# A change to a kernel

A Trainium2 kernel in raw Bass. Each change is traced through the code before it is run; then its result is given, and at the end why.

## The inputs

From the reference program:

~~~python
kernel_name = 'mk_gnn_resnorm_d1_gnn_r32_c02805'
_drawn_inputs = setup_inputs
def setup_inputs(seed: int=0):
    np.random.seed(seed)
    _w = jnp.asarray
    def _rec_inputs():
        import jax
        import jax.numpy as jnp
        _gk = jax.random.key(seed)
        x = -0.0005121 + 1.001 * jax.random.normal(jax.random.fold_in(_gk, 1), (50000, 64), jnp.float32)
        src = jax.random.randint(jax.random.fold_in(_gk, 2), (50000,), 0, 50000, jnp.int32)
        dst = jnp.minimum((50000 * jax.random.uniform(jax.random.fold_in(_gk, 3), (50000,)) ** 2.0).astype(jnp.int32), 49999)
        _o = jnp.argsort(dst, stable=True)
        src = src[_o]
        dst = dst[_o]
        edge_attr_64 = 0.000189758 + 1.00013 * jax.random.normal(jax.random.fold_in(_gk, 11), (50000, 64), jnp.float32)
        return (x, src, dst, edge_attr_64)
    x, src, dst, edge_attr_64 = _rec_inputs()
    def _L0_gnn_setup():
        import jax, jax.numpy as jnp
        import numpy as np
        N = 50000
        E = 25000
        D_IN = 64
        D_HID = 128
        EPS = 1e-07
        LN_EPS = 1e-05
        def _layer_norm(h, g, b):
            mu = jnp.mean(h, axis=-1, keepdims=True)
            var = jnp.mean((h - mu) ** 2, axis=-1, keepdims=True)
            return (h - mu) * jax.lax.rsqrt(var + LN_EPS) * g + b
        key = jax.random.key(seed)
        ks = jax.random.split(key, 10)
        x = jax.random.normal(ks[0], (N, D_IN), dtype=jnp.float32)
        edge_index = jax.random.randint(ks[1], (2, E), 0, N, dtype=jnp.int32)
        edge_attr = jax.random.normal(ks[2], (E, D_IN), dtype=jnp.float32)
        s1 = 1.0 / np.sqrt(D_IN)
        s2 = 1.0 / np.sqrt(D_HID)
        W1 = jax.random.uniform(ks[3], (D_HID, D_IN), jnp.float32, -s1, s1)
        b1 = jax.random.uniform(ks[4], (D_HID,), jnp.float32, -s1, s1)
        g1 = jnp.ones((D_HID,), jnp.float32)
        be1 = jnp.zeros((D_HID,), jnp.float32)
        W2 = jax.random.uniform(ks[5], (D_IN, D_HID), jnp.float32, -s2, s2)
        b2 = jax.random.uniform(ks[6], (D_IN,), jnp.float32, -s2, s2)
        return {'x': x, 'edge_index': edge_index, 'edge_attr': edge_attr, 'W1': W1, 'b1': b1, 'g1': g1, 'be1': be1, 'W2': W2, 'b2': b2}
    _L0_gnn_all = _L0_gnn_setup()
    _L0_gnn_in = {k: v for k, v in _L0_gnn_all.items() if k in ('W1', 'b1', 'g1', 'be1', 'W2', 'b2')}
    del _L0_gnn_all
    return {'x': x, 'src': src, 'dst': dst, 'edge_attr_64': edge_attr_64, 'L0_gnn_W1': _L0_gnn_in['W1'], 'L0_gnn_b1': _L0_gnn_in['b1'], 'L0_gnn_g1': _L0_gnn_in['g1'], 'L0_gnn_be1': _L0_gnn_in['be1'], 'L0_gnn_W2': _L0_gnn_in['W2'], 'L0_gnn_b2': _L0_gnn_in['b2']}
def setup_inputs(seed=0):
    import zlib
    import numpy as np
    out = dict(_drawn_inputs(seed))
    spreads = {'L0_gnn_g1': (1.0, 0.2), 'L0_gnn_be1': (0.0, 0.1)}
    factors = {}
    for name, (base, spread) in spreads.items():
        noise = np.random.default_rng([zlib.crc32(name.encode()), seed]).standard_normal(out[name].shape)
        drawn = base * np.exp(spread * noise) if base else spread * noise
        out[name] = jnp.asarray(drawn.astype(out[name].dtype))
    for name, factor in factors.items():
        out[name] = (out[name] * factor).astype(out[name].dtype)
    return out
~~~

## The kernel

This version passes the check below. Parts that the changes do not touch are left out, as marked.

~~~python
from contextlib import ExitStack
import concourse.bass as bass
from concourse import mybir
P = 128
C = 64
G = 4
GROUP = P * G
EPS = 1e-07
LN_EPS = 1e-05
NEVER = 1e30
ALU = mybir.AluOpType
ACT = mybir.ActivationFunctionType
F32 = mybir.dt.float32
BF16 = mybir.dt.bfloat16
I32 = mybir.dt.int32
AX_X = mybir.AxisListType.X
class Step:
    def __init__(self, turn, place, ring):
        self.turn = turn + place // ring
        self.slot = place % ring
        self.j = self.turn * ring + self.slot
        self.known = isinstance(turn, int)
class Slot:
    def __init__(self, turn, place, ring, steps):
        self.turn, self.place, self.ring, self.steps = turn, place, ring, steps
    def step(self, off):
        s = Step(self.turn, self.place + off, self.ring)
        if s.known and not 0 <= s.j < self.steps:
            return None
        return s
def pipeline(engine, body, steps, ring, before, after):
    lo = -(-(after + 2) // ring)
    hi = (steps - before - 1) // ring
    for i in range(-before, lo * ring):
        body(Slot(i // ring, i % ring, ring, steps))
    with engine.Fori(lo, hi) as turn:
        for place in range(ring):
            body(Slot(turn, place, ring, steps))
    for i in range(hi * ring, steps + after):
        body(Slot(i // ring, i % ring, ring, steps))
def wait(engine, sem, n):
    if isinstance(n, int) and n <= 0:
        return
    engine.wait_ge(sem, n)
def gnn_resnorm(nc, x, src, dst, edge_attr, W1, b1, g1, be1, W2, b2, out):
    N = x.shape[0]
    E = src.shape[0]
    F = W1.shape[0]
    assert x.shape[1] == C and F == P
    HALF = -(-E // (2 * GROUP)) * GROUP
    NI = HALF // GROUP
    TILES = HALF // P
    TG = TILES // 2
    NB = -(-N // GROUP)
    NC = NB * G
# ... lines 56 to 62 stand in the diff
    mask_dram = nc.dram_tensor("mask_dram", (4, HALF), BF16, kind="Internal").ap()
    seg_rows = nc.dram_tensor("seg_rows", (2 * HALF + 2, C), F32, kind="Internal").ap()
    with ExitStack() as ctx:
        def sb(name, shape, dt=F32):
            return ctx.enter_context(nc.sbuf_tensor(name, shape, dt))
        def sem(name):
            return ctx.enter_context(nc.semaphore(name))
        psum = ctx.enter_context(nc.psum_tensor("psum", [P, 8, 512], F32))
        ramp = sb("ramp", [P, P])
        ident = sb("ident", [P, P])
        minus_ident = sb("minus_ident", [P, P])
        center = sb("center", [P, P])
        mean_w = sb("mean_w", [P, P])
        ones = sb("ones", [P, P])
        before_w = sb("before_w", [P, P])
        node_ramp = sb("node_ramp", [P, P])
        col_ramp = sb("col_ramp", [P, NC])
        node_ids = sb("node_ids", [P, P], BF16)
        col_ids = sb("col_ids", [P, NC], BF16)
        raw = sb("raw", [P, 3, 4, P], I32)
        rawf = sb("rawf", [P, 3, 4, P])
        src_idx = sb("src_idx", [P, TILES, 2], I32)
        dst_f = sb("dst_f", [P, TILES, 2])
# ... lines 86 to 92 stand in the diff
        pick = sb("pick", [4, 2, P], BF16)
        mid_i = sb("mid_i", [P, 2], I32)
        mid_f = sb("mid_f", [P, 2])
        mid_cnt = sb("mid_cnt", [P, 4])
        mid_int = sb("mid_int", [P, 4], I32)
        w1_in = sb("w1_in", [P, 2, C])
        w2_in = sb("w2_in", [C, P])
        vecs = sb("vecs", [P, 3])
# ... lines 101 to 103 left out
        b2_row = sb("b2_row", [1, G, C])
        b2_rest = sb("b2_rest", [1, 2, G, C])
        b2_part = sb("b2_part", [1, 3, G, C], BF16)
# ... lines 107 to 115 stand in the diff
        e_exp = sb("e_exp", [P, 2, GROUP])
        c_exp = sb("c_exp", [P, 2, GROUP])
        e_msg = sb("e_msg", [P, 2, GROUP])
# ... lines 119 to 126 stand in the diff
        upto = sb("upto", [P, NB, G])
        block_n = sb("block_n", [P, NB])
        block_end = sb("block_end", [P, NB])
        block_0 = sb("block_0", [P, NB])
        some = sb("some", [P, NB, G])
        last_edge = sb("last_edge", [P, NB, G], I32)
# ... lines 133 to 144 left out
        z_log = sb("z_log", [P, 2, G])
        z_inv = sb("z_inv", [P, 2, G])
# ... lines 147 to 153 stand in the diff
        masks_made = sem("masks_made")
        masks_out = sem("masks_out")
        masks_here = sem("masks_here")
        idx_turned = sem("idx_turned")
        idx_made = sem("idx_made")
        w_turned = sem("w_turned")
# ... lines 160 to 170 stand in the diff
        maxed = sem("maxed")
        carried = sem("carried")
        drop_made = sem("drop_made")
        below_made = sem("below_made")
        c_made = sem("c_made")
        e_made = sem("e_made")
# ... lines 177 to 179 left out
        snapped = sem("snapped")
        log_made = sem("log_made")
        inv_made = sem("inv_made")
# ... lines 183 to 190 stand in the diff
        m_act = sem("m_act")
        merged_stored = sem("merged_stored")
        p_dve = sem("p_dve")
        p_pe = sem("p_pe")
# ... lines 195 to 216 left out
        out_stored = [sem(f"out_stored{i}") for i in range(R)]
        idx_ps = psum[:, 0:2, 0:4 * TG].rearrange("p a (g t) -> p a g t", g=4)
        w_ps = psum[:, 3, :]
        msg_ps = psum[:, 0:2, :]
        same_ps = psum[:, 2, :]
        drop_ps = psum[:, 3:5, :]
        back_ps = psum[:, 5, :]
        count_ps = psum[:, 6, 0:NC]
        small_ps = psum[:, 7, :]
# ... lines 226 to 229 left out
        def edge_rows(table, half, j):
            return table[bass.ds(j * GROUP + half * HALF, GROUP), :].rearrange("(k p) c -> p k c", p=P)
# ... lines 232 to 294 stand in the diff
            for q in range(2):
                for h in range(2):
# ... lines 297 to 299 left out
            sp.dma_start(masks[:, :], mask_dram).then_inc(masks_here, 16)
            sp.wait_ge(idx_made, 1)
# ... lines 302 to 312 stand in the diff
                        sp.dma_start(e_sum[:, s.slot, :, 0, :], edge_rows(edge_attr, 0, s.j)).then_inc(attr_here[s.slot], 16)
                        sp.dma_start(e_sum[:, s.slot, 0:full, 1, :], edge_attr[e0:e0 + full * P, :].rearrange(
                            "(k p) c -> p k c", p=P)).then_inc(attr_here[s.slot], 16)
                        sp.dma_start(e_sum[0:more, s.slot, full, 1, :], edge_attr[e0 + full * P:E, :]).then_inc(
                            attr_here[s.slot], 16)
                    else:
# ... lines 319 to 338 stand in the diff
                if s:
                    wait(sp, o_summed, s.j - 3)
                    sp.dma_start(last_slot[:, s.slot % 4, :], last_edge[:, bass.ds(s.j, 1), :].rearrange(
# ... lines 342 to 360 left out
        def _(pool):
# ... lines 362 to 372 left out
            pool.wait_ge(pads_set, 1)
            nc.gpsimd.memset(snap[:, :, :], 0.0).then_inc(zero_set, 1)
# ... lines 375 to 393 stand in the diff
                if s:
                    pool.wait_ge(last_here[s.slot], 16 * s.turn + 16)
                    wait(pool, o_summed, s.j - 3)
                    pool.sem_inc(gathers_open, 1)
                    for k in range(G):
                        nc.gpsimd.indirect_dma_start(
                            out=agg[:, s.slot % 4, k, :], out_offset=None, in_=seg_rows,
                            in_offset=bass.IndirectOffsetOnAxis(ap=last_slot[:, s.slot % 4, k:k + 1], axis=0),
# ... lines 402 to 404 left out
        def _(dve):
            v = nc.vector
            steps = [0]
            def then(ins, last=True):
                steps[0] += 1
                ins.then_inc(prep, 1)
                if last:
                    dve.wait_ge(prep, steps[0])
            dve.wait_ge(ramps_made, 6)
            then(v.memset(ones[:, :], 1.0), last=False)
# ... lines 415 to 420 stand in the diff
            then(v.tensor_copy(node_ids[:, :], node_ramp[:, :]), last=False)
            then(v.tensor_copy(col_ids[:, :], col_ramp[:, :]))
            for a in range(2):
                for h in range(2):
                    then(v.tensor_copy(pick[:, a, h * C:(h + 1) * C],
                                       ident[0:4, 2 * a + h:2 * a + h + 1].broadcast_to((4, C))), last=False)
# ... lines 427 to 437 stand in the diff
                return t[:, :, :].rearrange("p (g t) h -> p h g t", g=2)
            def idx(a):
                return idx_ps[:, a, :, :].rearrange("p (h g) t -> p h g t", h=2)
            for h in range(2):
                then(v.tensor_copy(by_tile(src_idx)[:, h], idx(0)[:, h]), last=False)
# ... lines 443 to 453 stand in the diff
            dve.wait_ge(idx_made, 1)
            then(v.tensor_tensor(mid_cnt[:, 1:2], mid_f[:, 0:1], mid_f[:, 1:2], ALU.is_equal))
# ... lines 456 to 473 left out
            then(v.tensor_tensor(b2_rest[:, 1], b2_rest[:, 0], b2_part[:, 1], ALU.subtract))
# ... lines 475 to 549 stand in the diff
            v.tensor_copy(mrg[:, 0:3], snap[:, bass.ds(turn_of, 1), :].rearrange("p a q -> p (a q)")).then_inc(m_dve, 1)
            dve.wait_ge(m_pe, 1)
            v.tensor_copy(mrg[0:C, 3:6], small_ps[0:C, 8:11]).then_inc(m_dve, 1)
# ... lines 553 to 560 left out
            v.scalar_tensor_tensor(mrg[0:C, 13:15], mrg[0:C, 4:6], mrg[0:C, 10:11], mrg[0:C, 11:13],
                                   ALU.mult, ALU.add).then_inc(m_dve, 1)
            dve.wait_ge(m_dve, 7)
# ... lines 564 to 593 stand in the diff
                    dve.wait_ge(agg_here[s.slot], 64 * s.turn + 64)
                    dve.wait_ge(x_here[s.slot], 16 * s.turn + 16)
                    wait(dve, o_turned, s.j - 1)
                    v.tensor_tensor(o_sum[:, s.slot % 2], agg[:, s.slot % 4], x_in[:, s.slot], ALU.add).then_inc(o_summed, 1)
                s = slot.step(-3)
                if s:
                    dve.wait_ge(hinv_made, s.j + 1)
                    wait(dve, y_made, s.j - 1)
                    v.scalar_tensor_tensor(h_n[:, s.slot % 2].rearrange("p r q n -> p r (q n)"), h_ps[:, s.slot % 4],
                                           b1_c[:, 0:1], inv[:, s.slot % 2], ALU.add, ALU.mult).then_inc(h_scaled, 1)
# ... lines 604 to 615 stand in the diff
                if s:
# ... lines 617 to 632 left out
        def _(pe):
            t = nc.tensor
            pe.wait_ge(consts_made, 1)
            for a in range(2):
# ... lines 637 to 642 stand in the diff
            t.transpose(w_ps[:, P:P + C], w2_in[:, :], ident[0:C, 0:C]).then_inc(w_turned, 1)
            pe.wait_ge(idx_made, 1)
            t.matmul(small_ps[:, 0:1], ones[:, :], mid_cnt[:, 0:1], start=True, stop=True).then_inc(mid_counted, 1)
            pe.wait_ge(w_made, 1)
            pe.wait_ge(masks_here, 16)
# ... lines 648 to 657 stand in the diff
                    t.matmul(same_ps, pick[:, 0, :], masks[:, bass.ds(s.j * GROUP, GROUP)],
                             start=True, stop=True).then_inc(same_spread, 1)
                s = slot.step(0)
                if s:
# ... lines 662 to 695 stand in the diff
            pe.wait_ge(weighed, NI)
            def nodes(slot):
# ... lines 698 to 723 left out
                if s:
                    pe.wait_ge(o_summed, s.j + 1)
                    wait(pe, o_copied, s.j)
                    for q in range(2):
                        ins = t.transpose(ot_ps[:, q * P:(q + 1) * P],
                                          o_sum[:, s.slot % 2, 2 * q:2 * q + 2, :].rearrange("p k c -> p (k c)"), ident[:, :])
                    ins.then_inc(o_turned, 1)
            pipeline(pe, nodes, NB, R, 0, 6)
        @block.scalar
# ... lines 733 to 767 stand in the diff
                    act.wait_ge(h_scaled, s.j + 1)
# ... lines 769 to 804 left out
def kernel(**inputs):
# ... lines 806 to 811 left out
    for name in _INS:
        a = _np.ascontiguousarray(inputs[name])
        arrays[f"in_{name}_dram"] = a
        args.append(nc.dram_tensor(f"in_{name}_dram", a.shape, _mybir.dt.from_np(a.dtype), kind="ExternalInput").ap())
    for i, (shape, dtype) in enumerate(_OUTS):
        dt = _mybir.dt.from_np(_np.dtype(dtype))
        args.append(nc.dram_tensor(f"out_{i}_dram", shape, dt, kind="ExternalOutput").ap())
# ... lines 819 to 822 left out
~~~

## The check

Each version is built for the chip and then run in the instruction-level simulator with its race detector on. The run must end, and the outputs must be finite and agree with the reference within bounds. A version can fail by a data race, a semaphore race, a deadlock, NaN or inf, wrong values, a read of memory that it has not written, or a refusal by the build. The simulator fills memory that was never written with NaN and refuses most reads of bytes that still belong to an earlier tile.

## Change 1, to the kernel above

~~~diff
--- before.py
+++ after.py
@@ -56,7 +56,9 @@
     assert TG <= P and NC % 2 == 0 and NC // 2 <= 256 and NC <= 512 and N < 65535
     ZERO_ROW = 2 * HALF
     SPARE_ROW = 2 * HALF + 1
+    RE = 4
     R = 8
+    EARLY = 2
     MID = HALF
     tail_nodes = (N - (NB - 1) * GROUP) // G
     assert (N - (NB - 1) * GROUP) % G == 0
@@ -86,7 +88,7 @@
         dst_i = sb("dst_i", [P, TILES, 2], I32)
         in_run = sb("in_run", [P, TILES])
         int_a = sb("int_a", [P, TILES, 2], I32)
-        dst_p = sb("dst_p", [P, TILES, 2])
+        minus_p = sb("minus_p", [P, TILES, 2])
         dst_c = sb("dst_c", [P, TILES, 2])
         same_rows = sb("same_rows", [P, 2, 4, P], BF16)
         masks = sb("masks", [4, HALF], BF16)
@@ -107,9 +109,8 @@
         ones_b = sb("ones_b", [1, P], BF16)
         eps_col = sb("eps_col", [P, 2])
         zero_row = sb("zero_row", [2, C])
-        src_slot = sb("src_slot", [P, 2, 2 * G], I32)
-        x_src = sb("x_src", [P, 2, G, 2, C])
-        e_sum = sb("e_sum", [P, 2, G, 2, C])
+        src_slot = sb("src_slot", [P, RE, G, 2], I32)
+        e_sum = sb("e_sum", [P, RE, G, 2, C])
         same_bc = sb("same_bc", [P, 2, GROUP])
         state = sb("state", [P, 2, 3, GROUP + 1])
         below = sb("below", [P, 2, GROUP])
@@ -119,8 +120,10 @@
         log_d = sb("log_d", [P, 2, GROUP])
         quot = sb("quot", [P, 2, GROUP])
         row_out = sb("row_out", [P, 2, G, 2, C])
+        off_p = sb("off_p", [P, 2 * G, P], BF16)
         hot_p = sb("hot_p", [P, 2, 2 * G, P], BF16)
         hot_c = sb("hot_c", [P, 2, 2 * G, NC], BF16)
+        one_col = sb("one_col", [P, 1])
         snap = sb("snap", [P, NI, 3])
         mrg = sb("mrg", [P, 16])
         count = sb("count", [P, NB, G])
@@ -147,7 +150,9 @@
         res = sb("res", [P, 4, G, C])
         pads_set = sem("pads_set")
         ramps_made = sem("ramps_made")
-        loaded = sem("loaded")
+        tiles_loaded = sem("tiles_loaded")
+        weights_loaded = sem("weights_loaded")
+        mask_cut = sem("mask_cut")
         zero_set = sem("zero_set")
         prep = sem("prep")
         consts_made = sem("consts_made")
@@ -160,11 +165,10 @@
         w_made = sem("w_made")
         mid_counted = sem("mid_counted")
         mid_made = sem("mid_made")
-        src_here = [sem(f"src_here{i}") for i in range(2)]
-        attr_here = [sem(f"attr_here{i}") for i in range(2)]
-        gathered = [sem(f"gathered{i}") for i in range(2)]
+        src_here = [sem(f"src_here{i}") for i in range(RE)]
+        attr_here = [sem(f"attr_here{i}") for i in range(RE)]
+        gathered = [sem(f"gathered{i}") for i in range(RE)]
         gathers_open = sem("gathers_open")
-        summed = sem("summed")
         turned = sem("turned")
         same_spread = sem("same_spread")
         same_copied = sem("same_copied")
@@ -183,8 +187,10 @@
         divided = sem("divided")
         turned_back = sem("turned_back")
         rows_made = sem("rows_made")
-        rows_stored = [sem(f"rows_stored{i}") for i in range(2)]
-        hot_made = sem("hot_made")
+        rows_stored = [sem(f"rows_stored{i}") for i in range(RE)]
+        off_made = sem("off_made")
+        hot_p_made = sem("hot_p_made")
+        hot_c_made = sem("hot_c_made")
         counted = sem("counted")
         m_dve = sem("m_dve")
         m_pe = sem("m_pe")
@@ -232,63 +238,40 @@
         def node_rows(table, j):
             return table[bass.ds(j * GROUP, GROUP), :].rearrange("(p k) c -> p k c", k=G)
         block = ctx.enter_context(nc.Block())
-        full_tiles = E // P
-        rest = E - full_tiles * P
-        groups = []
-        for g in range(4):
-            t0 = g * TG
-            n = max(0, min(TG, full_tiles - t0))
-            groups.append((t0, n, rest if 0 <= full_tiles - t0 < TG else 0))
-        n_loads = 0
-        for t0, n, r in groups:
-            n_loads += 2 * ((n > 0) + (r > 0))
-            n_loads += (1 if t0 in (0, 2 * TG) else 0) + (n > (t0 in (0, 2 * TG))) + (r > 0)
-        n_loads += 2 + 3 + 3 + G
+        full_tiles, rest = divmod(E, P)
+        whole = full_tiles // TG
+        over = full_tiles - whole * TG
+        assert whole == 3
+        def all_rows_stored(engine):
+            for i in range(RE):
+                engine.wait_ge(rows_stored[i], 32 * len(range(i, NI, RE)))
         @block.sync
         def _(sp):
+            def early(j):
+                for half in range(2):
+                    e0 = half * HALF + j * GROUP
+                    sp.dma_start(src_slot[:, j, :, half], src[e0:e0 + GROUP].rearrange("(k p) -> p k", p=P),
+                                 allow_slow_non_contiguous=True).then_inc(src_here[j], 16)
+            def tiles(a, table, shift):
+                if shift:
+                    sp.dma_start(raw[0:1, a, 0, 1:P], table[0:P - 1].rearrange("(t e) -> t e", t=1)).then_inc(tiles_loaded, 16)
+                    sp.dma_start(raw[1:TG, a, 0, :], table[P - 1:TG * P - 1].rearrange("(t e) -> t e", e=P)).then_inc(tiles_loaded, 16)
+                g0 = 1 if shift else 0
+                sp.dma_start(raw[0:TG, a, g0:whole, :], table[g0 * TG * P - shift:whole * TG * P - shift].rearrange(
+                    "(g t e) -> t g e", e=P, t=TG)).then_inc(tiles_loaded, 16)
+                e0 = whole * TG * P - shift
+                sp.dma_start(raw[0:over, a, whole, :], table[e0:e0 + over * P].rearrange(
+                    "(t e) -> t e", e=P)).then_inc(tiles_loaded, 16)
+                e0 += over * P
+                sp.dma_start(raw[over:over + 1, a, whole, 0:rest], table[e0:e0 + rest].rearrange(
+                    "(t e) -> t e", t=1)).then_inc(tiles_loaded, 16)
+            early(0)
             sp.wait_ge(pads_set, 1)
-            n = 0
-            for g, (t0, full, r) in enumerate(groups):
-                for a, table in enumerate((src, dst)):
-                    if full:
-                        sp.dma_start(raw[0:full, a, g, :], table[t0 * P:(t0 + full) * P].rearrange(
-                            "(t e) -> t e", e=P)).then_inc(loaded, 16)
-                        n += 1
-                    if r:
-                        e0 = (t0 + full) * P
-                        sp.dma_start(raw[full:full + 1, a, g, 0:r], table[e0:e0 + r].rearrange(
-                            "(t e) -> t e", t=1)).then_inc(loaded, 16)
-                        n += 1
-                first = 0
-                if t0 in (0, 2 * TG):
-                    e0 = t0 * P
-                    sp.dma_start(raw[0:1, 2, g, 1:P], dst[e0:e0 + P - 1].rearrange("(t e) -> t e", t=1)).then_inc(loaded, 16)
-                    n += 1
-                    first = 1
-                if full > first:
-                    e0 = (t0 + first) * P - 1
-                    sp.dma_start(raw[first:full, 2, g, :], dst[e0:e0 + (full - first) * P].rearrange(
-                        "(t e) -> t e", e=P)).then_inc(loaded, 16)
-                    n += 1
-                if r:
-                    e0 = (t0 + full) * P - 1
-                    sp.dma_start(raw[full:full + 1, 2, g, 0:r], dst[e0:e0 + r].rearrange(
-                        "(t e) -> t e", t=1)).then_inc(loaded, 16)
-                    n += 1
-            for c in range(2):
-                sp.dma_start(mid_i[:, c:c + 1], dst[MID - 1 + c:MID + c].rearrange("(a b) -> a b", a=1).broadcast_to((P, 1))).then_inc(loaded, 16)
-                n += 1
-            for c, v in enumerate((b1, g1, be1)):
-                sp.dma_start(vecs[:, c:c + 1], v.rearrange("(p a) -> p a", a=1)).then_inc(loaded, 16)
-                n += 1
-            sp.dma_start(w1_in[:, 0, :], W1).then_inc(loaded, 16)
-            sp.dma_start(w1_in[:, 1, :], W1).then_inc(loaded, 16)
-            sp.dma_start(w2_in[:, :], W2).then_inc(loaded, 16)
-            n += 3
-            for k in range(G):
-                sp.dma_start(b2_row[:, k, :], b2.rearrange("(a c) -> a c", a=1)).then_inc(loaded, 16)
-                n += 1
-            assert n == n_loads
+            tiles(1, dst, 0)
+            tiles(2, dst, 1)
+            tiles(0, src, 0)
+            for j in range(1, EARLY):
+                early(j)
             sp.wait_ge(zero_set, 1)
             sp.dma_start(seg_rows[ZERO_ROW:ZERO_ROW + 2, :], zero_row[:, :]).then_inc(merged_stored, 16)
             sp.wait_ge(masks_made, 2)
@@ -302,11 +285,14 @@
             def edges(slot):
                 s = slot.step(0)
                 if s:
-                    wait(sp, summed, s.j - 1)
-                    sp.dma_start(src_slot[:, s.slot, :], src_idx[:, bass.ds(s.j * G, G), :].rearrange(
-                        "p k h -> p (k h)")).then_inc(src_here[s.slot], 16)
-                    wait(sp, turned, s.j - 1)
-                    if s.known and s.j == NI - 1:
+                    wait(sp, turned, s.j - RE + 1)
+                    if s.known and s.j < EARLY:
+                        pass
+                    else:
+                        sp.dma_start(src_slot[:, s.slot, :, :], src_idx[:, bass.ds(s.j * G, G), :]).then_inc(src_here[s.slot], 16)
+                    if s.known and s.j < EARLY:
+                        pass
+                    elif s.known and s.j == NI - 1:
                         e0 = HALF + s.j * GROUP
                         full = (E - e0) // P
                         more = E - e0 - full * P
@@ -319,20 +305,13 @@
                         for half in range(2):
                             sp.dma_start(e_sum[:, s.slot, :, half, :], edge_rows(edge_attr, half, s.j)).then_inc(
                                 attr_here[s.slot], 16)
-                s = slot.step(-5)
+                s = slot.step(-7)
                 if s:
                     wait(sp, rows_made, s.j + 1)
                     for half in range(2):
-                        sp.dma_start(edge_rows(seg_rows, half, s.j), row_out[:, s.slot, :, half, :]).then_inc(
+                        sp.dma_start(edge_rows(seg_rows, half, s.j), row_out[:, s.slot % 2, :, half, :]).then_inc(
                             rows_stored[s.slot], 16)
-            pipeline(sp, edges, NI, 2, 0, 5)
-            sp.wait_ge(rows_stored[0], 32 * ((NI + 1) // 2))
-            sp.wait_ge(rows_stored[1], 32 * (NI // 2))
-            sp.wait_ge(m_dve, 9)
-            sp.wait_ge(merged_stored, 16)
-            row = sp.value_load(mid_int[0:1, 3:4], min_val=0, max_val=SPARE_ROW)
-            sp.dma_start(seg_rows[bass.ds(row, 1), :].rearrange("a c -> c a"), mrg[0:C, 15:16],
-                         allow_slow_non_contiguous=True).then_inc(merged_stored, 16)
+            pipeline(sp, edges, NI, RE, 0, 7)
             sp.wait_ge(p_dve, 10)
             def nodes(slot):
                 s = slot.step(0)
@@ -375,19 +354,18 @@
             def edges(slot):
                 s = slot.step(0)
                 if s:
-                    pool.wait_ge(src_here[s.slot], 16 * s.turn + 16)
-                    wait(pool, summed, s.j - 1)
+                    pool.wait_ge(src_here[s.slot], 16 * s.turn + (32 if s.slot < EARLY else 16))
+                    pool.wait_ge(attr_here[s.slot], 32 * s.turn + (48 if s.known and s.j == NI - 1 else 32))
                     pool.sem_inc(gathers_open, 1)
                     for k in range(G):
                         for half in range(2):
-                            n = 2 * k + half
                             nc.gpsimd.indirect_dma_start(
-                                out=x_src[:, s.slot, k, half, :], out_offset=None, in_=x,
-                                in_offset=bass.IndirectOffsetOnAxis(ap=src_slot[:, s.slot, n:n + 1], axis=0),
+                                out=e_sum[:, s.slot, k, half, :], out_offset=None, in_=x,
+                                in_offset=bass.IndirectOffsetOnAxis(ap=src_slot[:, s.slot, k, half:half + 1], axis=0),
+                                compute_op=ALU.add,
                             ).then_inc(gathered[s.slot], 16)
-            pipeline(pool, edges, NI, 2, 0, 0)
-            pool.wait_ge(rows_stored[0], 32 * ((NI + 1) // 2))
-            pool.wait_ge(rows_stored[1], 32 * (NI // 2))
+            pipeline(pool, edges, NI, RE, 0, 0)
+            all_rows_stored(pool)
             pool.wait_ge(merged_stored, 32)
             def nodes(slot):
                 s = slot.step(0)
@@ -415,6 +393,7 @@
             then(v.memset(mean_w[:, :], 1.0 / P), last=False)
             then(v.memset(eps_col[:, 0:1], EPS), last=False)
             then(v.memset(eps_col[:, 1:2], LN_EPS), last=False)
+            then(v.memset(one_col[:, :], 1.0), last=False)
             then(v.memset(state[:, 0, 0, 0:1], 0.0), last=False)
             then(v.tensor_scalar(ident[:, :], ramp[:, :], 0.0, None, ALU.is_equal), last=False)
             then(v.tensor_scalar(before_w[:, :], ramp[:, :], 0.0, None, ALU.is_gt), last=False)
@@ -427,11 +406,13 @@
             then(v.tensor_scalar(minus_ident[:, :], ident[:, :], -1.0, None, ALU.mult), last=False)
             then(v.tensor_scalar(center[:, :], ident[:, :], -1.0 / P, None, ALU.add), last=False)
             dve.wait_ge(prep, steps[0])
-            dve.wait_ge(loaded, 16 * n_loads)
+            dve.wait_ge(tiles_loaded, 176)
             v.tensor_copy(rawf[:, :, :, :], raw[:, :, :, :]).then_inc(consts_made, 1)
             dve.wait_ge(consts_made, 1)
             v.tensor_tensor(same_rows[:, 0], rawf[:, 1], rawf[:, 2], ALU.is_equal).then_inc(masks_made, 1)
             dve.wait_ge(masks_made, 1)
+            v.memset(same_rows[0:1, 0, 2, 0:1], 0.0).then_inc(mask_cut, 1)
+            dve.wait_ge(mask_cut, 1)
             v.tensor_scalar(same_rows[:, 1], same_rows[:, 0], -1.0, NEVER, ALU.add, ALU.mult).then_inc(masks_made, 1)
             dve.wait_ge(idx_turned, 1)
             def by_tile(t):
@@ -443,11 +424,12 @@
                 then(v.tensor_copy(by_tile(dst_f)[:, h], idx(1)[:, h]), last=False)
                 then(v.tensor_copy(by_tile(dst_i)[:, h], idx(1)[:, h]), last=h == 1)
             then(v.tensor_scalar(int_a[:, :, :], dst_i[:, :, :], 2, P - 1, ALU.arith_shift_right, ALU.bitwise_and))
-            then(v.tensor_copy(dst_p[:, :, :], int_a[:, :, :]))
+            then(v.tensor_scalar(minus_p[:, :, :], int_a[:, :, :], -1.0, None, ALU.mult))
             then(v.tensor_scalar(int_a[:, :, :], dst_i[:, :, :], 9, None, ALU.arith_shift_right))
             then(v.tensor_scalar(dst_c[:, :, :], int_a[:, :, :], float(G), float(-(NC // 2)), ALU.mult, ALU.add))
             then(v.tensor_scalar(int_a[:, :, :], dst_i[:, :, :], G - 1, None, ALU.bitwise_and))
             then(v.tensor_tensor(dst_c[:, :, :], dst_c[:, :, :], int_a[:, :, :], ALU.add))
+            dve.wait_ge(weights_loaded, 16 * 12)
             then(v.tensor_copy(mid_f[:, :], mid_i[:, :]))
             then(v.tensor_scalar(in_run[:, :], dst_f[:, :, 1], mid_f[:, 1:2], None, ALU.is_equal))
             v.tensor_reduce(mid_cnt[:, 0:1], in_run[:, :], AX_X, ALU.add).then_inc(idx_made, 1)
@@ -475,75 +457,93 @@
             then(v.tensor_copy(b2_part[:, 2], b2_rest[:, 1]))
             v.tensor_copy(b1_c[:, :], w_ps[:, P + C:P + C + 1]).then_inc(w_made, 1)
             column = dve.value_load(mid_int[0:1, 1:2], min_val=0, max_val=GROUP - 1)
+            def find_last_edges():
+                dve.wait_ge(counted, NI)
+                v.tensor_copy(count[:, :, :], count_ps.rearrange("p (b k) -> p b k", k=G)).then_inc(p_dve, 1)
+                dve.wait_ge(p_dve, 1)
+                v.tensor_copy(upto[:, :, 0], count[:, :, 0]).then_inc(p_dve, 1)
+                for k in range(1, G):
+                    dve.wait_ge(p_dve, k + 1)
+                    v.tensor_tensor(upto[:, :, k], upto[:, :, k - 1], count[:, :, k], ALU.add).then_inc(p_dve, 1)
+                dve.wait_ge(p_pe, 1)
+                v.tensor_copy(block_n[:, :], small_ps[:, 256:256 + NB]).then_inc(p_dve, 1)
+                dve.wait_ge(p_dve, 6)
+                v.tensor_tensor_scan(block_end[:, :], ones[:, 0:NB], block_n[:, :], 0.0, ALU.mult, ALU.add).then_inc(p_dve, 1)
+                dve.wait_ge(p_dve, 7)
+                v.tensor_tensor(block_0[:, :], block_end[:, :], block_n[:, :], ALU.subtract).then_inc(p_dve, 1)
+                dve.wait_ge(p_dve, 8)
+                v.tensor_tensor(block_0[:, :], block_0[:, :], small_ps[:, 128:128 + NB], ALU.add).then_inc(p_dve, 1)
+                v.tensor_scalar(some[:, :, :], count[:, :, :], 0.0, None, ALU.is_gt)
+                dve.wait_ge(p_dve, 9)
+                v.tensor_tensor(upto[:, :, :], upto[:, :, :], block_0[:, :].rearrange("p (b a) -> p b a", a=1).broadcast_to(
+                    (P, NB, G)), ALU.add).then_inc(mid_made, 1)
+                dve.wait_ge(mid_made, 1)
+                v.scalar_tensor_tensor(upto[:, :, :], upto[:, :, :], float(-1 - ZERO_ROW), some[:, :, :],
+                                       ALU.add, ALU.mult).then_inc(mid_made, 1)
+                dve.wait_ge(mid_made, 2)
+                v.tensor_scalar(last_edge[:, :, :], upto[:, :, :], float(ZERO_ROW), None, ALU.add).then_inc(p_dve, 1)
             def edges(slot):
-                s = slot.step(1)
-                if s:
-                    dve.wait_ge(gathered[s.slot], 128 * s.turn + 128)
-                    if s.known and s.j == NI - 1:
-                        dve.wait_ge(attr_here[s.slot], 32 * s.turn + 48)
-                    else:
-                        dve.wait_ge(attr_here[s.slot], 32 * s.turn + 32)
-                    v.tensor_tensor(e_sum[:, s.slot], e_sum[:, s.slot], x_src[:, s.slot], ALU.add).then_inc(summed, 1)
-                s = slot.step(0)
+                s = slot.step(0)
+                if s and s.known and s.j == NI - 1:
+                    find_last_edges()
                 if s:
                     dve.wait_ge(turned, s.j + 1)
                     dve.wait_ge(same_copied, s.j + 1)
                     wait(dve, carried, s.j)
                     wait(dve, drop_made, s.j - 1)
                     wait(dve, snapped, s.j - 1)
-                    v.tensor_tensor_scan(state[:, s.slot, 0, 1:], same_bc[:, s.slot, :], msg_ps[:, s.slot, :],
-                                         state[:, s.slot, 0, 0:1], ALU.mult, ALU.max).then_inc(maxed, 1)
+                    v.tensor_tensor_scan(state[:, s.slot % 2, 0, 1:], same_bc[:, s.slot % 2, :], msg_ps[:, s.slot % 2, :],
+                                         state[:, s.slot % 2, 0, 0:1], ALU.mult, ALU.max).then_inc(maxed, 1)
                 r = slot.step(-1)
                 if r:
                     dve.wait_ge(e_made, r.j + 1)
-                    v.scalar_tensor_tensor(e_msg[:, r.slot, :], msg_ps[:, r.slot, :], 0.0, e_exp[:, r.slot, :],
+                    v.scalar_tensor_tensor(e_msg[:, r.slot % 2, :], msg_ps[:, r.slot % 2, :], 0.0, e_exp[:, r.slot % 2, :],
                                            ALU.max, ALU.mult).then_inc(weighed, 1)
                     dve.wait_ge(c_made, r.j + 1)
                     wait(dve, log_made, r.j - 1)
                     first = r.known and r.j == 0
                     if not first:
                         dve.wait_ge(d_made, r.j)
-                    v.tensor_tensor_scan(state[:, r.slot, 1, 1:], c_exp[:, r.slot, :], e_exp[:, r.slot, :],
-                                         0.0 if first else state[:, 1 - r.slot, 1, GROUP:GROUP + 1],
+                    v.tensor_tensor_scan(state[:, r.slot % 2, 1, 1:], c_exp[:, r.slot % 2, :], e_exp[:, r.slot % 2, :],
+                                         0.0 if first else state[:, 1 - r.slot % 2, 1, GROUP:GROUP + 1],
                                          ALU.mult, ALU.add).then_inc(d_made, 1)
                 if s and not (s.known and s.j == NI - 1):
                     dve.wait_ge(maxed, s.j + 1)
                     wait(dve, drop_made, s.j)
-                    v.tensor_copy(state[:, 1 - s.slot, 0, 0:1], state[:, s.slot, 0, GROUP:GROUP + 1]).then_inc(carried, 1)
+                    v.tensor_copy(state[:, 1 - s.slot % 2, 0, 0:1], state[:, s.slot % 2, 0, GROUP:GROUP + 1]).then_inc(carried, 1)
                 if s:
                     dve.wait_ge(maxed, s.j + 1)
                     wait(dve, e_made, s.j - 1)
-                    v.scalar_tensor_tensor(below[:, s.slot, :], msg_ps[:, s.slot, :], 0.0, state[:, s.slot, 0, 1:],
+                    v.scalar_tensor_tensor(below[:, s.slot % 2, :], msg_ps[:, s.slot % 2, :], 0.0, state[:, s.slot % 2, 0, 1:],
                                            ALU.max, ALU.subtract).then_inc(below_made, 1)
-                    wait(dve, counted, s.j - 1)
-                    for k in range(G):
-                        for half in range(2):
-                            n = 2 * k + half
-                            v.tensor_scalar(hot_p[:, s.slot, n, :], node_ids[:, :], dst_p[:, bass.ds(s.j * G + k, 1), half],
-                                            None, ALU.is_equal)
-                            ins = v.tensor_scalar(hot_c[:, s.slot, n, :], col_ids[:, :],
-                                                  dst_c[:, bass.ds(s.j * G + k, 1), half], None, ALU.is_equal)
-                    ins.then_inc(hot_made, 1)
                 if r:
                     dve.wait_ge(weighed, r.j + 1)
                     if not first:
                         dve.wait_ge(a_made, r.j)
-                    v.tensor_tensor_scan(state[:, r.slot, 2, 1:], c_exp[:, r.slot, :], e_msg[:, r.slot, :],
-                                         0.0 if first else state[:, 1 - r.slot, 2, GROUP:GROUP + 1],
+                    v.tensor_tensor_scan(state[:, r.slot % 2, 2, 1:], c_exp[:, r.slot % 2, :], e_msg[:, r.slot % 2, :],
+                                         0.0 if first else state[:, 1 - r.slot % 2, 2, GROUP:GROUP + 1],
                                          ALU.mult, ALU.add).then_inc(a_made, 1)
                 q = slot.step(-2)
                 if q:
                     dve.wait_ge(inv_made, q.j + 1)
                     wait(dve, turned_back, q.j - 1)
-                    v.tensor_tensor(quot[:, q.slot, :], state[:, q.slot, 2, 1:], log_d[:, q.slot, :],
+                    v.tensor_tensor(quot[:, q.slot % 2, :], state[:, q.slot % 2, 2, 1:], log_d[:, q.slot % 2, :],
                                     ALU.mult).then_inc(divided, 1)
+                h = slot.step(2)
+                if h:
+                    wait(dve, counted, h.j - 1)
+                    for k in range(G):
+                        for half in range(2):
+                            ins = v.tensor_scalar(hot_c[:, h.slot % 2, 2 * k + half, :], col_ids[:, :],
+                                                  dst_c[:, bass.ds(h.j * G + k, 1), half], None, ALU.is_equal)
+                    ins.then_inc(hot_c_made, 1)
                 if r:
                     dve.wait_ge(a_made, r.j + 1)
                     dve.wait_ge(d_made, r.j + 1)
                     v.tensor_copy(snap[C:P, bass.ds(r.j, 1), :].rearrange("p a q -> p (a q)"),
-                                  state[C:P, r.slot, :, bass.ds(column + 1, 1)].rearrange("p q a -> p (q a)")).then_inc(snapped, 1)
+                                  state[C:P, r.slot % 2, :, bass.ds(column + 1, 1)].rearrange("p q a -> p (q a)")).then_inc(snapped, 1)
             dve.wait_ge(zero_set, 1)
-            pipeline(dve, edges, NI, 2, 1, 2)
+            pipeline(dve, edges, NI, RE, 2, 2)
             L = (NI - 1) % 2
             turn_of = dve.value_load(mid_int[0:1, 2:3], min_val=0, max_val=NI - 1)
             dve.wait_ge(snapped, NI)
@@ -564,30 +564,6 @@
             v.reciprocal(mrg[0:C, 12:13], mrg[0:C, 13:14]).then_inc(m_dve, 1)
             dve.wait_ge(m_dve, 8)
             v.tensor_scalar(mrg[0:C, 15:16], mrg[0:C, 14:15], mrg[0:C, 12:13], EPS, ALU.mult, ALU.add).then_inc(m_dve, 1)
-            dve.wait_ge(counted, NI)
-            v.tensor_copy(count[:, :, :], count_ps.rearrange("p (b k) -> p b k", k=G)).then_inc(p_dve, 1)
-            dve.wait_ge(p_dve, 1)
-            v.tensor_copy(upto[:, :, 0], count[:, :, 0]).then_inc(p_dve, 1)
-            for k in range(1, G):
-                dve.wait_ge(p_dve, k + 1)
-                v.tensor_tensor(upto[:, :, k], upto[:, :, k - 1], count[:, :, k], ALU.add).then_inc(p_dve, 1)
-            dve.wait_ge(p_pe, 1)
-            v.tensor_copy(block_n[:, :], small_ps[:, 256:256 + NB]).then_inc(p_dve, 1)
-            dve.wait_ge(p_dve, 6)
-            v.tensor_tensor_scan(block_end[:, :], ones[:, 0:NB], block_n[:, :], 0.0, ALU.mult, ALU.add).then_inc(p_dve, 1)
-            dve.wait_ge(p_dve, 7)
-            v.tensor_tensor(block_0[:, :], block_end[:, :], block_n[:, :], ALU.subtract).then_inc(p_dve, 1)
-            dve.wait_ge(p_dve, 8)
-            v.tensor_tensor(block_0[:, :], block_0[:, :], small_ps[:, 128:128 + NB], ALU.add).then_inc(p_dve, 1)
-            v.tensor_scalar(some[:, :, :], count[:, :, :], 0.0, None, ALU.is_gt)
-            dve.wait_ge(p_dve, 9)
-            v.tensor_tensor(upto[:, :, :], upto[:, :, :], block_0[:, :].rearrange("p (b a) -> p b a", a=1).broadcast_to(
-                (P, NB, G)), ALU.add).then_inc(mid_made, 1)
-            dve.wait_ge(mid_made, 1)
-            v.scalar_tensor_tensor(upto[:, :, :], upto[:, :, :], float(-1 - ZERO_ROW), some[:, :, :],
-                                   ALU.add, ALU.mult).then_inc(mid_made, 1)
-            dve.wait_ge(mid_made, 2)
-            v.tensor_scalar(last_edge[:, :, :], upto[:, :, :], float(ZERO_ROW), None, ALU.add).then_inc(p_dve, 1)
             def nodes(slot):
                 s = slot.step(0)
                 if s:
@@ -604,12 +580,9 @@
                 s = slot.step(-6)
                 if s:
                     dve.wait_ge(zinv_made, s.j + 1)
-                    if s.known:
-                        t = s.j - 4
-                        if t >= 0:
-                            dve.wait_ge(out_stored[t % R], 16 * (t // R) + 16)
-                    else:
-                        dve.wait_ge(out_stored[(s.slot - 4) % R], 16 * (s.turn + (s.slot - 4) // R) + 16)
+                    t = Step(s.turn, s.slot - 4, R)
+                    if not t.known or t.j >= 0:
+                        dve.wait_ge(out_stored[t.slot], 16 * t.turn + 16)
                     v.tensor_tensor(res[:, s.slot % 4], z[:, s.slot % 4], z_inv[:, s.slot % 2, :].rearrange(
                         "p (k a) -> p k a", a=1).broadcast_to((P, G, C)), ALU.mult).then_inc(normed, 1)
                 s = slot.step(-4)
@@ -637,6 +610,7 @@
                 for g in range(4):
                     ins = t.transpose(idx_ps[:, a, g, :], rawf[0:TG, a, g, :], ident[0:TG, 0:TG])
             ins.then_inc(idx_turned, 1)
+            pe.wait_ge(weights_loaded, 16 * 12)
             t.matmul(w_ps[:, 0:P], w1_in[:, :, :].rearrange("p a c -> p (a c)"),
                      center[:, :], start=True, stop=True)
             t.matmul(w_ps[:, P + C:P + C + 1], center[:, :], vecs[:, 0:1], start=True, stop=True)
@@ -648,10 +622,10 @@
             def edges(slot):
                 s = slot.step(1)
                 if s:
-                    pe.wait_ge(summed, s.j + 1)
+                    pe.wait_ge(gathered[s.slot], 128 * s.turn + 128)
                     wait(pe, weighed, s.j - 1)
                     for k in range(G):
-                        ins = t.transpose(msg_ps[:, s.slot, k * P:(k + 1) * P],
+                        ins = t.transpose(msg_ps[:, s.slot % 2, k * P:(k + 1) * P],
                                           e_sum[:, s.slot, k].rearrange("p h c -> p (h c)"), ident[:, :])
                     ins.then_inc(turned, 1)
                     wait(pe, same_copied, s.j)
@@ -662,34 +636,36 @@
                     pe.wait_ge(maxed, s.j + 1)
                     wait(pe, carried, s.j)
                     wait(pe, c_made, s.j - 1)
-                    t.matmul(drop_ps[:, s.slot, :], ident[:, :], state[:, s.slot, 0, 0:GROUP], start=True, stop=False,
+                    t.matmul(drop_ps[:, s.slot % 2, :], ident[:, :], state[:, s.slot % 2, 0, 0:GROUP], start=True, stop=False,
                              skip_group_check=True)
-                    t.matmul(drop_ps[:, s.slot, :], minus_ident[:, :], state[:, s.slot, 0, 1:], start=False, stop=False,
+                    t.matmul(drop_ps[:, s.slot % 2, :], minus_ident[:, :], state[:, s.slot % 2, 0, 1:], start=False, stop=False,
                              skip_group_check=True)
-                    t.matmul(drop_ps[:, s.slot, :], pick[:, 1, :], masks[:, bass.ds(s.j * GROUP, GROUP)],
+                    t.matmul(drop_ps[:, s.slot % 2, :], pick[:, 1, :], masks[:, bass.ds(s.j * GROUP, GROUP)],
                              start=False, stop=True, skip_group_check=True).then_inc(drop_made, 1)
-                r = slot.step(-1)
-                if r:
-                    pe.wait_ge(hot_made, r.j + 1)
-                    for n in range(2 * G):
-                        ins = t.matmul(count_ps, hot_p[:, r.slot, n, :], hot_c[:, r.slot, n, :],
-                                       start=(r.known and r.j == 0 and n == 0),
-                                       stop=(r.known and r.j == NI - 1 and n == 2 * G - 1), skip_group_check=True)
-                    ins.then_inc(counted, 1)
+                if s and s.known and s.j == NI - 1:
+                    pe.wait_ge(p_dve, 5)
+                    t.matmul(small_ps[:, 128:128 + NB], before_w[:, :], upto[:, :, G - 1], start=True, stop=True)
+                    t.matmul(small_ps[:, 256:256 + NB], ones[:, :], upto[:, :, G - 1], start=True, stop=True).then_inc(p_pe, 1)
                 q = slot.step(-2)
                 if q:
                     pe.wait_ge(divided, q.j + 1)
                     wait(pe, rows_made, q.j)
                     for k in range(G):
-                        ins = t.transpose(back_ps[:, k * P:(k + 1) * P], quot[:, q.slot, k * P:(k + 1) * P], ident[:, :])
+                        ins = t.transpose(back_ps[:, k * P:(k + 1) * P], quot[:, q.slot % 2, k * P:(k + 1) * P], ident[:, :])
                     ins.then_inc(turned_back, 1)
-            pipeline(pe, edges, NI, 2, 1, 2)
+                h = slot.step(2)
+                if h:
+                    pe.wait_ge(hot_p_made, h.j + 1)
+                    pe.wait_ge(hot_c_made, h.j + 1)
+                    for n in range(2 * G):
+                        ins = t.matmul(count_ps, hot_p[:, h.slot % 2, n, :], hot_c[:, h.slot % 2, n, :],
+                                       start=(h.known and h.j == 0 and n == 0),
+                                       stop=(h.known and h.j == NI - 1 and n == 2 * G - 1), skip_group_check=True)
+                    ins.then_inc(counted, 1)
+            pipeline(pe, edges, NI, RE, 2, 2)
             pe.wait_ge(m_dve, 1)
             t.matmul(small_ps[0:C, 8:11], ident[:, C:P], mrg[:, 0:3], start=True, stop=True).then_inc(m_pe, 1)
             pe.wait_ge(m_dve, 2)
-            pe.wait_ge(p_dve, 5)
-            t.matmul(small_ps[:, 128:128 + NB], before_w[:, :], upto[:, :, G - 1], start=True, stop=True)
-            t.matmul(small_ps[:, 256:256 + NB], ones[:, :], upto[:, :, G - 1], start=True, stop=True).then_inc(p_pe, 1)
             pe.wait_ge(p_dve, 10)
             pe.wait_ge(rows_made, NI)
             pe.wait_ge(c_made, NI)
@@ -733,35 +709,71 @@
         def _(act):
             a = nc.scalar
             a.preload_act_table_set("natural_log_exp_and_others")
+            for j in range(EARLY):
+                for half in range(2):
+                    act.dma_start(e_sum[:, j, :, half, :], edge_rows(edge_attr, half, j)).then_inc(attr_here[j], 16)
+            for c in range(2):
+                act.dma_start(mid_i[:, c:c + 1], dst[MID - 1 + c:MID + c].rearrange(
+                    "(a b) -> a b", a=1).broadcast_to((P, 1))).then_inc(weights_loaded, 16)
+            act.dma_start(w1_in[:, 0, :], W1).then_inc(weights_loaded, 16)
+            act.dma_start(w1_in[:, 1, :], W1).then_inc(weights_loaded, 16)
+            act.dma_start(w2_in[:, :], W2).then_inc(weights_loaded, 16)
+            for c, table in enumerate((b1, g1, be1)):
+                act.dma_start(vecs[:, c:c + 1], table.rearrange("(p a) -> p a", a=1)).then_inc(weights_loaded, 16)
+            for k in range(G):
+                act.dma_start(b2_row[:, k, :], b2.rearrange("(a c) -> a c", a=1)).then_inc(weights_loaded, 16)
+            act.wait_ge(idx_made, 1)
+            def stored_before(s, back):
+                t = Step(s.turn, s.slot - back, RE)
+                if not t.known or t.j >= 0:
+                    act.wait_ge(rows_stored[t.slot], 32 * t.turn + 32)
             def edges(slot):
                 s = slot.step(1)
                 if s:
                     act.wait_ge(same_spread, s.j + 1)
                     wait(act, maxed, s.j - 1)
-                    a.activation(same_bc[:, s.slot, :], same_ps, ACT.Copy).then_inc(same_copied, 1)
+                    a.activation(same_bc[:, s.slot % 2, :], same_ps, ACT.Copy).then_inc(same_copied, 1)
                 s = slot.step(0)
                 if s:
                     act.wait_ge(drop_made, s.j + 1)
                     wait(act, a_made, s.j - 1)
-                    a.activation(c_exp[:, s.slot, :], drop_ps[:, s.slot, :], ACT.Exp).then_inc(c_made, 1)
+                    a.activation(c_exp[:, s.slot % 2, :], drop_ps[:, s.slot % 2, :], ACT.Exp).then_inc(c_made, 1)
                     act.wait_ge(below_made, s.j + 1)
-                    a.activation(e_exp[:, s.slot, :], below[:, s.slot, :], ACT.Exp).then_inc(e_made, 1)
+                    a.activation(e_exp[:, s.slot % 2, :], below[:, s.slot % 2, :], ACT.Exp).then_inc(e_made, 1)
                 r = slot.step(-1)
                 if r:
                     act.wait_ge(d_made, r.j + 1)
                     wait(act, divided, r.j - 1)
-                    a.activation(log_d[:, r.slot, :], state[:, r.slot, 1, 1:], ACT.Ln).then_inc(log_made, 1)
+                    a.activation(log_d[:, r.slot % 2, :], state[:, r.slot % 2, 1, 1:], ACT.Ln).then_inc(log_made, 1)
                     act.wait_ge(log_made, r.j + 1)
-                    a.activation(log_d[:, r.slot, :], log_d[:, r.slot, :], ACT.Exp, scale=-1.0).then_inc(inv_made, 1)
+                    a.activation(log_d[:, r.slot % 2, :], log_d[:, r.slot % 2, :], ACT.Exp, scale=-1.0).then_inc(inv_made, 1)
                 q = slot.step(-2)
                 if q:
                     act.wait_ge(turned_back, q.j + 1)
-                    wait(act, rows_stored[q.slot], 32 * q.turn)
-                    a.activation(row_out[:, q.slot].rearrange("p k h c -> p (k h c)"), back_ps, ACT.Identity,
+                    stored_before(q, 2)
+                    a.activation(row_out[:, q.slot % 2].rearrange("p k h c -> p (k h c)"), back_ps, ACT.Identity,
                                  bias=eps_col[:, 0:1]).then_inc(rows_made, 1)
-            pipeline(act, edges, NI, 2, 1, 2)
+                h = slot.step(2)
+                if h:
+                    wait(act, hot_p_made, h.j)
+                    for k in range(G):
+                        for half in range(2):
+                            ins = a.activation(off_p[:, 2 * k + half, :], node_ids[:, :], ACT.Abs,
+                                               bias=minus_p[:, bass.ds(h.j * G + k, 1), half])
+                    ins.then_inc(off_made, 1)
+                    act.wait_ge(off_made, h.j + 1)
+                    wait(act, counted, h.j - 1)
+                    a.activation(hot_p[:, h.slot % 2], off_p[:, :, :], ACT.Relu, scale=-1.0,
+                                 bias=one_col[:, 0:1]).then_inc(hot_p_made, 1)
+            pipeline(act, edges, NI, RE, 2, 2)
             act.wait_ge(m_dve, 5)
             a.activation(mrg[0:C, 9:11], mrg[0:C, 7:9], ACT.Exp).then_inc(m_act, 1)
+            row = act.value_load(mid_int[0:1, 3:4], min_val=0, max_val=SPARE_ROW)
+            act.wait_ge(m_dve, 9)
+            all_rows_stored(act)
+            act.wait_ge(merged_stored, 16)
+            act.dma_start(seg_rows[bass.ds(row, 1), :].rearrange("a c -> c a"), mrg[0:C, 15:16],
+                          allow_slow_non_contiguous=True).then_inc(merged_stored, 16)
             def nodes(slot):
                 s = slot.step(-3)
                 if s:
~~~

### Trace

1. The diff, in order.
 - Constants: `RE = 4`, `EARLY = 2`.
 - Buffers: `dst_p` becomes `minus_p`; `x_src` goes; `src_slot` and `e_sum` get 4 slots; `off_p` and `one_col` are new.
 - Semaphores: `loaded` splits into `tiles_loaded` and `weights_loaded`; `mask_cut`, `off_made`, `hot_p_made`, `hot_c_made` are new; `summed` and `hot_made` go; per-slot lists grow to RE.
 - SP: new `early` and `tiles` loads; the edge loop uses ring 4 with `after` 7; the merged-row store leaves.
 - Pool: gathers accumulate into `e_sum`.
 - DVE: mask cut, `minus_p`, a weights wait, `find_last_edges` moved into the edge loop, `hot_c` at step +2.
 - DVE nodes: the `out_stored` wait is rewritten.
 - PE: waits on `gathered`; the two prefix matmuls into `small_ps` (bank 7) move into the last edge step; counting (bank 6) moves to step +2.
 - ACT: early loads, weight loads, `hot_p` through Abs and Relu, the merged-row store.

2. Sizes. E = N = 50000, so HALF = 49*512 = 25088, NI = 49, TILES = 196, TG = 98, NB = 98, NC = 392. `full_tiles, rest` = 390, 80; `whole` = 3, `over` = 96. SBUF: `x_src` frees 4096 bytes per partition, `e_sum` adds 4096, `off_p` adds 2048; the growth is small.

3. Tile loads. `tiles(1)` issues 3 DMAs, `tiles(2)` 5, `tiles(0)` 3: 11*16 = 176, the value in `dve.wait_ge(tiles_loaded, 176)`. For the shifted table, group 0 rows 1..97 take 97*128 elements, groups 1..2 take 2*98*128, group 3 takes 96*128 plus 80. Group 2's first element is now `dst[HALF - 1]` instead of a pad. Does the second half then continue the first? `v.memset(same_rows[0:1, 0, 2, 0:1], 0.0)` cuts it, with a `mask_cut` wait before its reader. Row 97 of group 3 relies on the pads, whose lines are left out and unchanged; `sp.wait_ge(pads_set, 1)` still precedes these loads.

4. Weights. ACT issues 2+2+1+3+4 = 12 DMAs, and both PE and DVE wait `16 * 12` before `w1_in`, `mid_i` and `vecs` are read.

5. Edge inputs. `src_here[0]` gets 32 in turn 0, then 16 per turn; Pool waits `16 * s.turn + 32` for slots 0 and 1, and `+ 16` for 2 and 3. `attr_here` gives 32 per turn; j = 48 has slot 0, turn 12, and adds 48 to 384 = 432, matching the special case. Is an accumulate racing with the plain attr load? The Trainium skill on DMA says an accumulate beside another access of the same bytes must wait for that DMA's semaphore; Pool waits the full `attr_here` count first. Each (k, half) destination is separate. SWDGE is the path that page requires for accumulation. Reuse: SP at j = 4 waits `turned >= 1`, which follows all eight gathers of j = 0. At j = 48 the padding lanes of slot 0 keep finite data of j = 44.

6. `idx_ps` and `msg_ps` share banks 0 and 1. With `summed` gone, does the first transpose run over unread indices? PE passes `pe.wait_ge(idx_made, 1)` earlier, and `idx_made` follows the copies. This closes.

7. One-hot on ACT. `off_p` holds |id - p|, integers up to 127, exact in BF16; Relu of 1 - off_p gives 1 or 0. The skill's ScalarE page lists relu and abs in every table set. `minus_p` and `one_col` precede `idx_made`, which ACT waits on. `off_p` reuse is held by `wait(act, hot_p_made, h.j)`, `hot_p` reuse by `wait(act, counted, h.j - 1)`. ACT's `row_out` reuse: q.j = 2 waits `rows_stored[0] >= 32`, the store of j = 0.

8. Loop bounds. For DVE, PE and ACT, `pipeline(..., NI, RE, 2, 2)` gives lo = 1, hi = 46//4 = 11: known trips i = -2..3, a loop over i = 4..43, known trips 44..50. So i = 48 is known and the `s.j == NI - 1` branches are emitted.

9. First and middle trips, in wait order. At i = -2 only group 0's one-hots and count run. At i = 20, PE turns 21 after `weighed >= 20`, made by DVE at i = 20 from ACT's i = 19 work; drop 20 needs DVE's scan 20, which needs only transpose 20 from PE's i = 19; the quotient transpose takes 18; count 22 needs `hot_c` 22 and `hot_p` 22, each needing `counted >= 21`, reached by PE at i = 18. No cycle in steady state.

10. Last trip, i = 48. DVE begins with `if s and s.known and s.j == NI - 1: find_last_edges()`. That stands before the scan that increments `maxed`. Inside, `counted >= 49` is met, since PE counted group 48 at i = 46. The count copy and the four `upto` steps bring `p_dve` to 5. Then comes `dve.wait_ge(p_pe, 1)`.

11. Who increments `p_pe`? On PE it is the `small_ps[:, 256:256 + NB]` matmul, inside `if s and s.known and s.j == NI - 1:`. In the same trip, ahead of it, stands `pe.wait_ge(maxed, s.j + 1)` for the drop matmuls, which is `maxed >= 49`.

12. Can `maxed` reach 49? Its increment is on the DVE scan, once per group; groups 0..47 give 48. The 49th belongs to group 48, and in DVE's program order it stands after `find_last_edges()`. DVE executes no later instruction until `p_pe` is 1. PE's queue may pull weight loads forward by the skill's account, but matmuls stay in program order, so the prefix matmuls cannot pass the blocked drop.

13. Is there an escape? A second `p_pe` increment in unseen lines would have to be old; in the old order it would also have released DVE before the prefix matmuls wrote `small_ps`, so none is implied. In the old code DVE asked for `p_pe` after all scans, and PE issued the prefix matmuls after the pipeline, so the wait was satisfiable. Now DVE holds `p_pe >= 1` with `maxed` at 48, and PE holds `maxed >= 49` with `p_pe` at 0. The cycle is closed on every schedule.

14. Remaining places. The merged-row store on ACT waits `m_dve >= 9`, all rows and the zero row, which orders it. The nodes rewrite gives the same slot and turn as before: t = j - 4. Neither is reached.

15. Weighing. Loads, semaphore counts, buffer reuse and the one-hot arithmetic close. The certain fault is the cross wait in trip 48 between DVE (`p_pe`) and PE (`maxed`), with no data race found before it. The forecast is a deadlock.

Verdict before the run: it deadlocks (chance of passing: 3 in 100).

### Result

The version deadlocked.

~~~text
DeadlockException: Deadlock detected!
simulate(): machine quiescent with 13 timeline(s) still parked — deadlock:
  Core 0: PE waits for DVE, DVE waits for PE.
  The program has branches, so an instruction said to be still to come may never run.
  Core 0: PE is stuck at I-3049 (EventSemaphore, just before kernel.py:639): maxed (Sem133) is 48 and must be >= 49. DVE I-2130 (TensorScalarPtr, kernel.py:495) would add 1, but comes 10 instructions after I-2111, where DVE is stuck.
  Core 0: DVE is stuck at I-2111 (TensorCopy, kernel.py:469): p_pe (Sem161) is 0 and must be >= 1. PE I-3055 (Matmult, kernel.py:648) would add 1, but comes 5 instructions after I-3049, where PE is stuck.
  Core 0: ACT is stuck at I-4097 (EventSemaphore, just be
~~~

## Trying a fix

Steps 10 to 13 found it: PE parks on `maxed` at 48, needing 49, while DVE parks on `p_pe` at 0, needing 1. The ACT line is cut. Repair: issue PE's prefix matmuls ahead of its `maxed` wait, keeping `find_last_edges()` early.

~~~diff
--- before.py
+++ after.py
@@ -633,4 +633,8 @@
                              start=True, stop=True).then_inc(same_spread, 1)
                 s = slot.step(0)
+                if s and s.known and s.j == NI - 1:
+                    pe.wait_ge(p_dve, 5)
+                    t.matmul(small_ps[:, 128:128 + NB], before_w[:, :], upto[:, :, G - 1], start=True, stop=True)
+                    t.matmul(small_ps[:, 256:256 + NB], ones[:, :], upto[:, :, G - 1], start=True, stop=True).then_inc(p_pe, 1)
                 if s:
                     pe.wait_ge(maxed, s.j + 1)
@@ -643,8 +647,4 @@
                     t.matmul(drop_ps[:, s.slot % 2, :], pick[:, 1, :], masks[:, bass.ds(s.j * GROUP, GROUP)],
                              start=False, stop=True, skip_group_check=True).then_inc(drop_made, 1)
-                if s and s.known and s.j == NI - 1:
-                    pe.wait_ge(p_dve, 5)
-                    t.matmul(small_ps[:, 128:128 + NB], before_w[:, :], upto[:, :, G - 1], start=True, stop=True)
-                    t.matmul(small_ps[:, 256:256 + NB], ones[:, :], upto[:, :, G - 1], start=True, stop=True).then_inc(p_pe, 1)
                 q = slot.step(-2)
                 if q:
~~~

In trip 48 PE now needs only `p_dve >= 5`, which DVE reaches from `counted >= 49`, made at trip 46. `p_pe` then releases DVE to the last scan, and `maxed` reaches 49. The wait counts do not change, and bank 7 has no other open group. The remaining risk is a fault after trip 48 that the deadlock hid, in the merged-row store or the node waits. The printed orders there close, so a pass is likely. Chance of passing: 87 in 100.

The patched version passed the check.

The pass confirms that the deadlock is gone and that no later fault shows in the simulator; the patched version was not run on a chip. The patch cures the fault: `find_last_edges()` keeps its early place, and the last scan already stood behind the prefix matmuls, so no overlap is given up. Placing `find_last_edges()` directly after the scan on DVE would break the same cycle; no run tested that.

## Why change 1 failed

The rule comes from the code: an increment must not stand behind a wait that the other engine satisfies only after waiting for that increment. In the passing kernel DVE ran the prefix steps after all its scans, and PE issued the two matmuls after its pipeline, so `maxed` was already complete.

A chip would hang too, since each of the two waits can be met only by an instruction that stands behind the other (not run on a chip).

The trace in hindsight. Steps 10 to 12 decided it: they quote both waits and place both increments behind them.

One word in step 9 is too strong: scan 20 does not need only transpose 20, since DVE also waits there for `same_copied` >= 21, which ACT makes at i = 19, and for `carried`, `drop_made` and `snapped`. All of these come from earlier trips, so the step's conclusion stands. The recount agrees: 11 * 16 = 176 tile loads, 12 weight loads, 384 + 48 = 432 for `attr_here`, `lo` = 1 and `hi` = 11, `p_dve` at 5.

Step 13 ruled out a second `p_pe` increment in left-out lines by inference; the message, with `p_pe` at 0, settles it. Step 3's pads rest on left-out lines. The patched version keeps the loads, gathers and one-hot code of steps 3 to 7, and its pass supports those closings in the simulator only.

To carry over. When a block that waits moves ahead of an increment on one engine, or an increment moves behind a wait, list in program order the waits before each increment concerned, and check that none stands behind a wait that another engine satisfies only after waiting, directly or through a third engine, for that increment.
